# A change to a kernel

A Trainium2 kernel in raw Bass. Each change is traced through the code before it is run; then its result is given, and at the end why.

## The inputs

From the reference program:

~~~python
kernel_name = 'mk_conv_seq_d2_conv_nchw512_r2_78c13a'
~~~

The reference program's inputs, by name, type and shape:

~~~text
x: float32 [2, 256, 32, 32]
L0_conv_bn1_g: float32 [256]
L0_conv_bn1_b: float32 [256]
L0_conv_bn2_g: float32 [256]
L0_conv_bn2_b: float32 [256]
L0_conv_qw: float32 [8, 32, 32]
L0_conv_kw: float32 [8, 32, 32]
L0_conv_vw: float32 [8, 32, 32]
L0_conv_out_w: float32 [256, 256]
L0_conv_out_b: float32 [256]
L0_conv_off_dw_w: float32 [32, 1, 6, 6]
L0_conv_off_dw_b: float32 [32]
L0_conv_off_pw_w: float32 [2, 32]
L0_conv_cpb_w1: float32 [2, 64]
L0_conv_cpb_b1: float32 [64]
L0_conv_cpb_w2: float32 [64, 64]
L0_conv_cpb_b2: float32 [64]
L0_conv_cpb_w3: float32 [64, 1]
L0_conv_cpb_b3: float32 [1]
L0_conv_mlp_w1: float32 [1024, 256]
L0_conv_mlp_b1: float32 [1024]
L0_conv_mlp_w2: float32 [256, 1024]
L0_conv_mlp_b2: float32 [256]
L1_conv_W_qkv: float32 [256, 768]
L1_conv_b_qkv: float32 [768]
L1_conv_W_out: float32 [256, 256]
L1_conv_b_out: float32 [256]
~~~

## The kernel

This version passes the check below. Parts that the changes do not touch are left out, as marked.

~~~python
import concourse.bass as bass
from concourse import mybir
from contextlib import ExitStack
import numpy as np
P = 128
B, C, H, W = 2, 256, 32, 32
N = H * W
CT = C // P
T = B * CT
NH, D = 8, 32
G = B * NH
HP = P // D
KD = 8
J = KD * KD
FT = 4 * C // P
TAPS, STRIDE = 6, 4
PADW, PADR = W + 2, 36
CH = 64
HALF = N // 2
NK = N // P
BN_INV = 1.0 / float(np.sqrt(np.float32(1.0 + 1e-5)))
SCALE = D ** -0.5
CHUNKS, STEPS = 8, 64
PARTS_S = [0, 0, 1, 1, 0, 2]
PARTS_W = [0, 1, 0, 1, 2, 0]
NR = len(PARTS_S)
ROWS = 4 * NR + 3
RING = 4
AHEAD2 = 3
AHEAD1 = AHEAD2 + RING
LOG_MAX = 1.5
Q_STACK = [[0, 0, 1, 1], [0, 2, 1, 2]]
K_STACK = [[0, 1, 0, 1], [2, 0, 2, 1]]
VEC = {}
_at = 0
for _n, _w in [("bn1_g", 2), ("bn1_b", 2), ("bn2_g", 2), ("bn2_b", 2), ("out_b", 2), ("mlp_b2", 2), ("b_out", 2),
# ... lines 37 to 40 left out
NVEC = _at
def build(nc, d, out):
    fp32, bf16, fp16, fp32r = mybir.dt.float32, mybir.dt.bfloat16, mybir.dt.float16, mybir.dt.float32r
    i32 = mybir.dt.int32
    ALU, ACT, AX = mybir.AluOpType, mybir.ActivationFunctionType, mybir.AxisListType
    ctx = ExitStack()
    with ctx:
        def sb(name, shape, dt=fp32):
            return ctx.enter_context(nc.sbuf_tensor(name, shape, dt))
        def sem(name):
            return ctx.enter_context(nc.semaphore(name))
        def dram(name, shape, dt):
            return nc.dram_tensor(name, shape, dt, kind="Internal").ap()
        grid_d = dram("grid_d", [2 * G, J], fp32)
        s_d = dram("s_d", [3, 2, G, J * W], bf16)
        w1_d = dram("w1_d", [3, 3, CH], bf16)
        q_d = dram("q_d", [3, G * D, N], bf16)
        k_d = dram("k_d", [3, G * D, N], bf16)
        vec = sb("vec", [P, NVEC])
        ident = sb("ident", [P, P])
        gridj = sb("gridj", [2 * G, J])
        gridq = sb("gridq", [2 * G, W])
        X = sb("X", [P, T, N])
        XN = sb("XN", [P, T, N])
# ... lines 65 to 67 left out
        vw = sb("vw", [P, CT, P])
# ... lines 69 to 94 left out
        BT = sb("BT", [P, G, HALF])
        big = sb("big", [P, 12, N])
        kvs = sb("kvs", [P, T, J])
        ks = sb("ks", [P, T, J])
        vs = sb("vs", [J, T, P])
        mv = [sb(f"mv{i}", [P, N], bf16) for i in range(2)]
        gb = m1[:, :, :]
        hx = m2[:, 0:4, :].rearrange("p a b -> p (a b)")
        h1h, h1l = sb("h1h", [P, RING, HALF], fp32r), sb("h1l", [P, RING, HALF], fp32r)
# ... lines 104 to 110 left out
        s3 = BT[0:2 * G, 12:16, :].rearrange("p a b -> p (a b)")
        xnT = big[:, 0:4, :]
        wsm = big[:, 4:12, :]
        att = [big[0:J, i, :] for i in (0, 1)]
        prob = [big[:, 10 + i // 2, HALF * (i % 2):HALF * (i % 2 + 1)] for i in range(4)]
        ao = big[:, 2:6, :]
        hm = big[:, 6:10, :].rearrange("p a b -> p (a b)").rearrange("p (f n) -> p f n", f=FT)
        spt = [gb[0:2 * G, 0, :].bitcast(bf16), gb[0:2 * G, 1, :].bitcast(bf16), m2[0:2 * G, 0:4, :].rearrange("p a b -> p (a b)").bitcast(bf16)]
        ps = ctx.enter_context(nc.psum_tensor("ps", [P, 8 * 512], fp32))
        def bank(i, n=1):
            return ps[:, 512 * i:512 * (i + n)]
        z1 = [bank(i) for i in (0, 1, 5, 6)]
        z2 = [bank(i) for i in (2, 3)]
        def v(name, i=0, n=1):
            a = VEC[name][0] + i
            return vec[:, a:a + n]
# ... lines 127 to 135 left out
        ws_ready, kv_ready, kv_saved, k_ready, v_ready, k_saved, v_saved = (
            sem(x) for x in ("ws_ready", "kv_ready", "kv_saved", "k_ready", "v_ready", "k_saved", "v_saved"))
# ... lines 138 to 144 left out
        shifted, exped, normed, aT_ready, aT_saved, o_ready, o_saved = (
            sem(x) for x in ("shifted", "exped", "normed", "aT_ready", "aT_saved", "o_ready", "o_saved"))
        y_ready, x1_ready, xn2_ready, hid_ready, hid_saved, m_ready, x2_ready = (
            sem(x) for x in ("y_ready", "x1_ready", "xn2_ready", "hid_ready", "hid_saved", "m_ready", "x2_ready"))
        p_ready, f_ready, f_hi, f_res, f_mid, f_lo = (
            sem(x) for x in ("p_ready", "f_ready", "f_hi", "f_res", "f_mid", "f_lo"))
        parts_out = [sem("parts_out0"), sem("parts_out1")]
        max_done, rec_done = sem("max_done"), sem("rec_done")
        vv_ready, vv_saved = sem("vv_ready"), sem("vv_saved")
        st_in = [sem("st_in0"), sem("st_in1")]
        sc_ready, mx_ready, pr_ready, pT_ready, pTa_saved, pTd_saved, oo_ready, oo_saved = (
            sem(x) for x in ("sc_ready", "mx_ready", "pr_ready", "pT_ready", "pTa_saved", "pTd_saved", "oo_ready", "oo_saved"))
        rT_ready, rT_saved, fin_ready, fin_saved, stored = (
            sem(x) for x in ("rT_ready", "rT_saved", "fin_ready", "fin_saved", "stored"))
        V = big[:, 0:4, :].rearrange("p a b -> p (a b)").rearrange("p (j n d) -> p j n d", j=NK, n=G)
        RES = big[:, 4:8, :].rearrange("p a b -> p (a b)").rearrange("p (i n d) -> p i n d", i=NK, n=G)
        rT = XN
        PR = [big[:, 8, :], big[:, 9, :]]
        PTS = [big[:, 10, :], big[:, 11, :]]
        F = [BT[:, 0:2, :].rearrange("p a b -> p (a b)"), BT[:, 2:4, :].rearrange("p a b -> p (a b)")]
        R = [BT[:, 4:6, :].rearrange("p a b -> p (a b)"), BT[:, 6:8, :].rearrange("p a b -> p (a b)")]
        part = [[BT[:, 8 + 3 * i + a, :].bitcast(bf16) for a in range(3)] for i in range(2)]
        QS = [[BT[:, 4 * i + a, :].bitcast(bf16) for a in range(2)] for i in range(2)]
        KS = [[BT[:, 4 * i + 2 + a, :].bitcast(bf16) for a in range(2)] for i in range(2)]
        amax = [sb(f"amax{i}", [P, 1]) for i in range(2)]
        aneg = [sb(f"aneg{i}", [P, 1]) for i in range(2)]
        asum = [sb(f"asum{i}", [P, 1]) for i in range(4)]
        arec = [sb(f"arec{i}", [P, 1]) for i in range(2)]
# ... lines 173 to 176 left out
        def _(sp):
# ... lines 178 to 219 left out
            sp.dma_start(gb[:, :, :].rearrange("p a b -> p (a b)"),
                         grid_d.rearrange("a b -> (a b)").partition_broadcast(P)).then_inc(grid_in, 16)
            sp.wait_ge(ws_ready, NK)
            sp.wait_ge(q_copied, T)
            for dst, src, n in ((outw, "out_wT", CT), (m1, "m1T", CT), (m2, "m2T", FT), (wqkv, "wqkv", CT), (wout, "wout", CT)):
                sp.dma_start(dst[:, :, :], d[src].rearrange("(t p) n -> p t n", p=P)).then_inc(ld_late, 16)
            sp.dma_start(bv[:, :, :], d["bv"].partition_broadcast(P)).then_inc(ld_late, 16)
            for n in range(2 * T):
                which, t = n // T, n % T
                dst = (q_d, k_d)[which]
                for a, s in enumerate((f_hi, f_mid, f_lo)):
                    sp.wait_ge(s, n + 1)
                    sp.dma_start(dst[a, P * t:P * (t + 1), :], part[n % 2][a]).then_inc(parts_out[n % 2], 16)
            def load_head(i, n):
                for st in range(2):
                    for r in range(HP):
                        sp.dma_start(QS[i][st][D * r:D * (r + 1), :],
                                     q_d[Q_STACK[st][r], bass.ds(n * D, D), :]).then_inc(st_in[i], 16)
                        sp.dma_start(KS[i][st][D * r:D * (r + 1), :],
                                     k_d[K_STACK[st][r], bass.ds(n * D, D), :]).then_inc(st_in[i], 16)
            for i in range(2):
                sp.wait_ge(parts_out[i], 48 * T)
            load_head(0, 0)
            load_head(1, 1)
            with sp.Fori(0, G // 2 - 1) as k:
                sp.wait_ge(sc_ready, 16 * k + 8)
                load_head(0, 2 * k + 2)
                sp.wait_ge(sc_ready, 16 * k + 16)
                load_head(1, 2 * k + 3)
            for n in range(T):
                for hf in range(2):
                    sp.wait_ge(fin_saved, 2 * n + hf + 1)
                    sp.dma_start(out_v[:, n // CT, n % CT, HALF * hf:HALF * (hf + 1)],
                                 X[:, n, HALF * hf:HALF * (hf + 1)]).then_inc(stored, 16)
            sp.wait_ge(stored, 16 * 2 * T)
        @block.gpsimd
        def _(pool):
            for m in (qw[:, :, :], kw[:, :, :], vw[:, :, :], w2T[:, :], w2bd[:, :], wl1[:, :],
                      qpad[:, :, :], pwl[:, :, :, :], sy[:, :, :, :]):
                pool.memset(m, 0.0).then_inc(cleared, 1)
            pool.wait_ge(ld_vec, 64)
            for g in range(G + 1):
                pool.tensor_copy(sx[:, g, :, :], v("one_rows").unsqueeze(2).to_broadcast((P, CHUNKS, W))).then_inc(cleared, 1)
            def spread(i, g, jj):
                shape = (P, H, W)
                pool.tensor_tensor(mv[i][:, :].rearrange("p (a b) -> p a b", a=H),
                                   sx[:, g, jj, :].unsqueeze(1).to_broadcast(shape),
                                   sy[:, g, jj, :].unsqueeze(2).to_broadcast(shape), ALU.add).then_inc(mv_ready, 1)
            pool.wait_ge(q_saved, 2 * T)
            pool.wait_ge(xT_ready, 2 * T)
            for t in range(T):
                row = PADR * t + 1
                pool.tensor_copy(XN[:, t, :].rearrange("p (a b) -> p a b", b=W), qpad[:, row:row + H, 1:1 + W]).then_inc(q_copied, 1)
            pool.wait_ge(s_in, 16 * 4 * NR)
            def low2(m):
                if m % RING != RING - 1:
                    pool.tensor_tensor(h2l[m % RING], h2[m % RING], h2h[m % RING], ALU.subtract).then_inc(h2l_pool, 1)
            spread(0, 0, 0)
            spread(1, 0, 1)
            for m in range(AHEAD2):
                pool.wait_ge(h2h_ready, m + 1)
                low2(m)
            with pool.Fori(0, G) as g:
                for m in range(AHEAD2, STEPS + AHEAD2):
                    if m % RING != RING - 1:
                        pool.wait_ge(h2h_ready, STEPS * g + m + 1)
                        low2(m)
                    if m % 8 == 5:
                        c = m // 8 + 2
                        pool.wait_ge(z1_ready, STEPS * g + 8 * (c - 1))
                        spread(c % 2, g + c // CHUNKS, c % CHUNKS)
        @block.scalar
        def _(act):
            act.dma_start(w1s[:, :], d["cw1"]).then_inc(ld_w1, 16)
            act.wait_ge(scales_ready, 1)
            for t in range(T):
                act.wait_ge(ld_x[t // CT], 16)
                act.activation(XN[:, t, :], X[:, t, :], ACT.Identity, scale=sc[:, t % CT:t % CT + 1],
                               bias=v("bn1_b", t % CT)).then_inc(xn_ready, 1)
            for r in range(2 * T):
                act.wait_ge(xT_ready, r + 1)
                act.activation(xnT[:, r // 2, HALF * (r % 2):HALF * (r % 2 + 1)], bank(r), ACT.Identity).then_inc(xT_saved, 1)
            act.wait_ge(conv_ready, 1)
            act.activation(gel[:, :, :], conv[:, :, :], ACT.Gelu, bias=v("dw_b")).then_inc(gelu_ready, 1)
# ... lines 304 to 310 left out
            for i in range(NK + 1):
                dst, src, pixel = (hx[:, :], gb[:, 0, :], v("px")) if i == 0 else (wsm[:, i - 1, :], gb[:, 1, :], v("py", i - 1))
                act.activation(dst, src, ACT.Abs, scale=-1.0, bias=pixel).then_inc(abs_ready, 1)
                act.wait_ge(abs_ready, i + 1)
                act.activation(dst, dst, ACT.Relu, scale=-1.0, bias=1.0).then_inc(hat_ready, 1)
            act.wait_ge(kv_ready, 1)
            act.activation(kvs[:, :, :], bank(1)[:, 0:T * J].rearrange("p (t j) -> p t j", t=T), ACT.Identity).then_inc(kv_saved, 1)
            act.wait_ge(k_ready, 1)
            act.activation(ks[:, :, :], bank(2)[:, 0:T * J].rearrange("p (t j) -> p t j", t=T), ACT.Identity,
                           scale=SCALE).then_inc(k_saved, 1)
            act.wait_ge(v_ready, 1)
            act.activation(vs[:, :, :], ps[0:J, 512 * 3:512 * 4].rearrange("p (t o) -> p t o", t=T), ACT.Identity).then_inc(v_saved, 1)
            def high1(m):
                act.activation(h1h[:, m % RING, :], z1[m % RING], ACT.Relu).then_inc(h1h_ready, 1)
            def relu2(m):
                act.activation(h2[m % RING], z2[m % 2], ACT.Relu, bias=cs[:, 9:10]).then_inc(h2_ready, 1)
            for m in range(RING):
                act.wait_ge(z1_ready, m + 1)
# ... lines 329 to 341 left out
            for g in range(G + 2):
                if g < G:
                    act.wait_ge(shifted, g + 1)
                    act.activation(prob[g % 4], prob[g % 4], ACT.Exp).then_inc(exped, 1)
                if g >= 2:
                    e = g - 2
                    act.wait_ge(aT_ready, e + 1)
                    act.activation(att[e % 2], ps[0:J, 1024:1024 + N], ACT.Identity).then_inc(aT_saved, 1)
                    if e % HP == HP - 1:
                        t = e // HP
                        act.wait_ge(o_ready, t + 1)
                        act.activation(ao[:, t, :], bank(4 + 2 * (t % 2), 2), ACT.Identity).then_inc(o_saved, 1)
            for n in range(T):
                for ct in range(CT):
                    b, hf = n // 2, n % 2
                    act.wait_ge(x1_ready, CT * n + ct + 1)
                    act.activation(XN[:, CT * b + ct, HALF * hf:HALF * (hf + 1)], X[:, CT * b + ct, HALF * hf:HALF * (hf + 1)],
                                   ACT.Identity, scale=sc[:, CT + ct:CT + ct + 1], bias=v("bn2_b", ct)).then_inc(xn2_ready, 1)
            for n in range(T):
                for f in range(FT):
                    act.wait_ge(hid_ready, FT * n + f + 1)
                    act.activation(hm[:, f, :], bank(f % 4), ACT.Gelu, bias=v("mlp_b1", f)).then_inc(hid_saved, 1)
            for n in range(2 * T):
                which, t = n // T, n % T
                i = n % 2
                act.wait_ge(p_ready, n + 1)
                if n >= 2:
                    act.wait_ge(f_lo, n - 1)
                    act.wait_ge(parts_out[i], 48 * (n // 2))
                act.activation(F[i], bank(2 * i, 2), ACT.Identity, bias=v(("bq", "bk")[which], t % CT)).then_inc(f_ready, 1)
                act.wait_ge(f_ready, n + 1)
                act.activation(part[i][0], F[i], ACT.Copy).then_inc(f_hi, 1)
                act.wait_ge(f_res, n + 1)
                act.activation(part[i][1], R[i], ACT.Copy).then_inc(f_mid, 1)
            with act.Fori(0, G // 2) as k:
                for u in range(16):
                    act.wait_ge(mx_ready, 16 * k + u + 1)
                    act.activation(PR[u % 2], bank(2 * (u % 2), 2), ACT.Exp, scale=SCALE, bias=aneg[u % 2][:, :],
                                   accum_out=asum[u % 4][:, :]).then_inc(pr_ready, 1)
                    act.wait_ge(pT_ready, 16 * k + u + 1)
                    act.activation(PTS[u % 2][:, 0:HALF], bank(4), ACT.Identity).then_inc(pTa_saved, 1)
            for n in range(2 * T):
                act.wait_ge(rT_ready, n + 1)
                act.activation(rT[:, n // 2, HALF * (n % 2):HALF * (n % 2 + 1)], bank(n % 4), ACT.Identity).then_inc(rT_saved, 1)
        @block.vector
        def _(dve):
            chain = [0]
            def link(ins):
                chain[0] += 1
                ins.then_inc(dve_chain, 1)
                dve.wait_ge(dve_chain, chain[0])
# ... lines 393 to 476 left out
            def low1(m):
                dve.scalar_tensor_tensor(h1l[:, m % RING, :], z1[m % RING], 0.0, h1h[:, m % RING, :].bitcast(fp32),
                                         ALU.max, ALU.subtract).then_inc(h1l_ready, 1)
            def high2(m):
                dve.tensor_copy(h2h[m % RING], h2[m % RING]).then_inc(h2h_ready, 1)
# ... lines 482 to 504 left out
            def normalise(e):
                pr = prob[e % 4].rearrange("p (i j) -> p i j", j=J)
                dve.wait_ge(exped, e + 1)
                link(dve.tensor_reduce(ssum[e % 2][:, :], pr, AX.X, ALU.add))
                link(dve.reciprocal(srec[e % 2][:, :], ssum[e % 2][:, :]))
                dve.tensor_tensor(pr, pr, srec[e % 2][:, :].unsqueeze(2).to_broadcast(shape), ALU.mult).then_inc(normed, 1)
# ... lines 511 to 529 left out
            for n in range(T):
                b, hf = n // 2, n % 2
                for ct in range(CT):
# ... lines 533 to 535 left out
                    dve.wait_ge(xn2_ready, r + 1)
                    dve.scalar_tensor_tensor(xs, bank(4 + r % 4), v("mlp_b2", ct), xs, ALU.add, ALU.add).then_inc(x2_ready, 1)
            for n in range(2 * NK):
                b, jt = n // NK, n % NK
                dve.wait_ge(vv_ready, n + 1)
                dve.tensor_tensor(V[:, jt, NH * b:NH * (b + 1), :], bank(4 + n % 4)[:, 0:C].rearrange("p (n d) -> p n d", d=D),
                                  bv[:, :, :], ALU.add).then_inc(vv_saved, 1)
            for n in range(2 * T):
                i = n % 2
                dve.wait_ge(f_hi, n + 1)
                dve.tensor_tensor(R[i], F[i], part[i][0], ALU.subtract).then_inc(f_res, 1)
                dve.wait_ge(f_mid, n + 1)
                dve.tensor_tensor(part[i][2], R[i], part[i][1], ALU.subtract).then_inc(f_lo, 1)
            dve.sem_inc(oo_saved, 1)
            with dve.Fori(0, G // 2) as k:
                def move(u):
                    dve.wait_ge(pT_ready, 16 * k + u + 1)
                    dve.tensor_copy(PTS[u % 2][:, HALF:N], bank(5)).then_inc(pTd_saved, 1)
                def norm(u):
                    dve.wait_ge(oo_ready, 16 * k + u + 1)
                    dve.reciprocal(arec[u % 2][:, :], asum[u % 4][:, :]).then_inc(rec_done, 1)
                    dve.wait_ge(rec_done, 16 * k + u + 1)
                    dve.tensor_scalar(RES[:, u % NK, 2 * k + u // NK, :], bank(6 + u % 2)[:, 0:D], arec[u % 2][:, :], None,
                                      ALU.mult).then_inc(oo_saved, 1)
                for u in range(16):
                    dve.wait_ge(sc_ready, 16 * k + u + 1)
                    dve.tensor_reduce(amax[u % 2][:, :], bank(2 * (u % 2), 2), AX.X, ALU.max).then_inc(max_done, 1)
                    dve.wait_ge(max_done, 16 * k + u + 1)
                    dve.tensor_scalar(aneg[u % 2][:, :], amax[u % 2][:, :], -SCALE, None, ALU.mult).then_inc(mx_ready, 1)
                    if u >= 1:
                        move(u - 1)
                    if u >= 2:
                        norm(u - 2)
                move(15)
                for u in (14, 15):
                    norm(u)
            for n in range(2 * T):
                b, ct, hf = n // 4, n // 2 % 2, n % 2
                xs = X[:, CT * b + ct, HALF * hf:HALF * (hf + 1)]
                dve.wait_ge(fin_ready, n + 1)
                dve.scalar_tensor_tensor(xs, bank(4 + n % 4), v("b_out", ct), xs, ALU.add, ALU.add).then_inc(fin_saved, 1)
        @block.tensor
        def _(pe):
            pe.wait_ge(bound_in, 1)
            pe.matmul(bank(0)[:, 0:1], w2l[:, :].bitcast(fp32), cs[:, 4:5], start=True, stop=True).then_inc(bound_ready, 1)
            pe.wait_ge(w2s_ready, 1)
            pe.wait_ge(ld_vec, 64)
# ... lines 583 to 614 left out
                last = pe.matmul(bank(2)[:, J * t:J * (t + 1)], kw[:, t % CT, :], kvs[:, t, :], start=True, stop=True)
            last.then_inc(k_ready, 1)
            for t in range(T):
                last = pe.matmul(ps[0:J, 512 * 3 + P * t:512 * 3 + P * (t + 1)], kvs[:, t, :], vw[:, t % CT, :], start=True, stop=True)
            last.then_inc(v_ready, 1)
            def layer1(m, g):
                c, q, hf = m // 8, m % 8 // 2, m % 2
                if m % 8 == 0:
                    pe.wait_ge(mv_ready, CHUNKS * g + c + 1)
                pe.matmul(z1[m % RING], wl1[32 * q:32 * q + ROWS, :], mv[c % 2][32 * q:32 * q + ROWS, HALF * hf:HALF * (hf + 1)],
                          start=True, stop=True).then_inc(z1_ready, 1)
            def layer2(m, g):
                pe.wait_ge(h1l_ready, STEPS * g + m + 1)
                pe.matmul(z2[m % 2], w2h[:, :], h1h[:, m % RING, :], start=True, stop=False)
                pe.matmul(z2[m % 2], w2h[:, :], h1l[:, m % RING, :], start=False, stop=False)
                pe.matmul(z2[m % 2], w2l[:, :], h1h[:, m % RING, :], start=False, stop=True).then_inc(z2_ready, 1)
            def layer3(m, g):
                c, q, hf = m // 8, m % 8 // 2, m % 2
                if m % RING == RING - 1:
                    pe.wait_ge(h2l_dve, STEPS // RING * g + (m + 1) // RING)
                else:
                    pe.wait_ge(h2l_pool, (STEPS - STEPS // RING) * g + m + 1 - (m + 1) // RING)
                a = P - 1 - (J * hf + 8 * q + c)
                pe.matmul(bank(4), w3s[:, a:a + P], h2h[m % RING], start=(m == 0), stop=False)
                return pe.matmul(bank(4), w3s[:, a:a + P], h2l[m % RING], start=False, stop=(m == STEPS - 1))
# ... lines 640 to 657 left out
            def sims(g):
                t, h = g // HP, g % HP
                if g >= 2:
                    pe.wait_ge(shifted, g - 1)
                for i in range(NK):
                    a = J * (i // 4)
                    pe.matmul(bank(g % 2)[:, J * i:J * (i + 1)], BT[:, g, P * (i % 4):P * (i % 4 + 1)], ident[:, a:a + J],
                              start=(i == 0), stop=False, skip_group_check=True)
                for i in range(NK):
                    last = pe.matmul(bank(g % 2)[:, J * i:J * (i + 1)], XN[D * h:D * (h + 1), t, P * i:P * (i + 1)],
                                     ks[D * h:D * (h + 1), t, :], start=False, stop=True, skip_group_check=True)
                last.then_inc(qk_ready, 1)
            pe.wait_ge(h1l_ready, STEPS * G + AHEAD1)
# ... lines 671 to 676 left out
            for g in range(G):
                t, h = g // HP, g % HP
                if g + 2 < G:
                    sims(g + 2)
                pe.wait_ge(normed, g + 1)
                for i in range(NK):
                    last = pe.transpose(ps[0:J, 1024 + P * i:1024 + P * (i + 1)], prob[g % 4][:, J * i:J * (i + 1)], ident[:, :])
                last.then_inc(aT_ready, 1)
                pe.wait_ge(aT_saved, g + 1)
                if h == 0 and t >= 2:
                    pe.wait_ge(o_saved, t - 1)
                for hf in range(2):
                    a = 512 * (4 + 2 * (t % 2) + hf)
                    last = pe.matmul(ps[D * h:D * (h + 1), a:a + HALF], vs[:, t, D * h:D * (h + 1)],
                                     att[g % 2][:, HALF * hf:HALF * (hf + 1)], start=True, stop=True)
                if h == HP - 1:
                    last.then_inc(o_ready, 1)
            pe.wait_ge(ld_late, 16 * 6)
# ... lines 695 to 728 left out
            for n in range(2 * NK):
                b, jt = n // NK, n % NK
                if n >= 4:
                    pe.wait_ge(vv_saved, n - 3)
                for kt in range(CT):
                    last = pe.matmul(bank(4 + n % 4)[:, 0:C], X[:, CT * b + kt, P * jt:P * (jt + 1)], wv[:, kt, 2, :],
                                     start=(kt == 0), stop=(kt == CT - 1))
                last.then_inc(vv_ready, 1)
            for n in range(2 * T):
                which, t = n // T, n % T
                b, mt = t // CT, t % CT
                if n >= 2:
                    pe.wait_ge(f_ready, n - 1)
                for hf in range(2):
                    for kt in range(CT):
                        last = pe.matmul(bank(2 * (n % 2) + hf), wv[:, kt, which, P * mt:P * (mt + 1)],
                                         X[:, CT * b + kt, HALF * hf:HALF * (hf + 1)], start=(kt == 0), stop=(kt == CT - 1))
                last.then_inc(p_ready, 1)
            def scores(u):
                i, it = u // NK, u % NK
                for jh in range(2):
                    for st in range(2):
                        last = pe.matmul(bank(2 * (u % 2) + jh), QS[i][st][:, P * it:P * (it + 1)],
                                         KS[i][st][:, HALF * jh:HALF * (jh + 1)], start=(st == 0), stop=(st == 1))
                last.then_inc(sc_ready, 1)
            def weigh(u, k):
                pe.wait_ge(pTa_saved, 16 * k + u + 1)
                pe.wait_ge(pTd_saved, 16 * k + u + 1)
                pe.wait_ge(oo_saved, 16 * k + max(u - 1, 0) + 1)
                for jt in range(NK):
                    last = pe.matmul(bank(6 + u % 2)[:, 0:D], PTS[u % 2][:, P * jt:P * (jt + 1)], V[:, jt, 2 * k + u // NK, :],
                                     start=(jt == 0), stop=(jt == NK - 1))
                last.then_inc(oo_ready, 1)
            pe.wait_ge(vv_saved, 2 * NK)
            pe.wait_ge(f_ready, 2 * T)
            with pe.Fori(0, G // 2) as k:
                pe.wait_ge(st_in[0], 256 * k + 256)
                scores(0)
                for u in range(16):
                    if u + 1 == NK:
                        pe.wait_ge(st_in[1], 256 * k + 256)
                    if u + 1 < 16:
                        if u >= 1:
                            pe.wait_ge(pr_ready, 16 * k + u)
                        scores(u + 1)
                    if u >= 1:
                        weigh(u - 1, k)
                    pe.wait_ge(pr_ready, 16 * k + u + 1)
                    for jt in range(NK):
                        last = pe.transpose(bank(4, 2)[:, P * jt:P * (jt + 1)], PR[u % 2][:, P * jt:P * (jt + 1)], ident[:, :])
                    last.then_inc(pT_ready, 1)
                weigh(15, k)
            pe.wait_ge(oo_saved, 16 * (G // 2) + 1)
            for n in range(2 * T):
                t, hf = n // 2, n % 2
                b, ct = t // CT, t % CT
# ... lines 785 to 800 left out
def kernel(**inputs):
# ... lines 802 to 807 left out
    def col(x):
        return x.reshape(-1, P).T
    def rep(x, n):
        return _np.tile(x, (n, 1))
    bqkv = a[L1 + "b_qkv"].reshape(NH, 3, D)
    part = _np.arange(P)
# ... lines 814 to 825 left out
    arrays = {
        "x": a["x"].reshape(B, C, N), "vecs": vecs, "ident": _np.eye(P, dtype=_np.float32),
        "gridj": _np.concatenate([_np.tile(j % KD, (G, 1)), _np.tile(j // KD, (G, 1))]).astype(_np.float32),
        "gridq": _np.tile(gq, (2 * G, 1)),
# ... lines 830 to 836 left out
    d = {k: nc.dram_tensor("in_" + k, v.shape, _mybir.dt.from_np(v.dtype), kind="ExternalInput").ap() for k, v in arrays.items()}
    out = nc.dram_tensor("out", (B, C, N), _mybir.dt.float32, kind="ExternalOutput").ap()
# ... lines 839 to 842 left out
~~~

## The check

Each version is built for the chip and then run in the instruction-level simulator with its race detector on. The run must end, and the outputs must be finite and agree with the reference within bounds. A version can fail by a data race, a semaphore race, a deadlock, NaN or inf, wrong values, a read of memory that it has not written, or a refusal by the build. The simulator fills memory that was never written with NaN and refuses most reads of bytes that still belong to an earlier tile.

## Change 1, to the kernel above

~~~diff
--- before.py
+++ after.py
@@ -29,8 +29,8 @@
 AHEAD2 = 3
 AHEAD1 = AHEAD2 + RING
 LOG_MAX = 1.5
-Q_STACK = [[0, 0, 1, 1], [0, 2, 1, 2]]
-K_STACK = [[0, 1, 0, 1], [2, 0, 2, 1]]
+Q_STACK, K_STACK = [0, 0, 1, 1], [0, 1, 0, 1]
+UNITS = 2 * NK
 VEC = {}
 _at = 0
 for _n, _w in [("bn1_g", 2), ("bn1_b", 2), ("bn2_g", 2), ("bn2_b", 2), ("out_b", 2), ("mlp_b2", 2), ("b_out", 2),
@@ -54,8 +54,8 @@
         grid_d = dram("grid_d", [2 * G, J], fp32)
         s_d = dram("s_d", [3, 2, G, J * W], bf16)
         w1_d = dram("w1_d", [3, 3, CH], bf16)
-        q_d = dram("q_d", [3, G * D, N], bf16)
-        k_d = dram("k_d", [3, G * D, N], bf16)
+        q_d = dram("q_d", [2, G * D, N], fp32)
+        k_d = dram("k_d", [2, G * D, N], fp32)
         vec = sb("vec", [P, NVEC])
         ident = sb("ident", [P, P])
         gridj = sb("gridj", [2 * G, J])
@@ -96,7 +96,7 @@
         big = sb("big", [P, 12, N])
         kvs = sb("kvs", [P, T, J])
         ks = sb("ks", [P, T, J])
-        vs = sb("vs", [J, T, P])
+        vs = sb("vs", [P, T, P])
         mv = [sb(f"mv{i}", [P, N], bf16) for i in range(2)]
         gb = m1[:, :, :]
         hx = m2[:, 0:4, :].rearrange("p a b -> p (a b)")
@@ -111,7 +111,7 @@
         s3 = BT[0:2 * G, 12:16, :].rearrange("p a b -> p (a b)")
         xnT = big[:, 0:4, :]
         wsm = big[:, 4:12, :]
-        att = [big[0:J, i, :] for i in (0, 1)]
+        att = [big[:, 0, HALF * i:HALF * (i + 1)] for i in (0, 1)]
         prob = [big[:, 10 + i // 2, HALF * (i % 2):HALF * (i % 2 + 1)] for i in range(4)]
         ao = big[:, 2:6, :]
         hm = big[:, 6:10, :].rearrange("p a b -> p (a b)").rearrange("p (f n) -> p f n", f=FT)
@@ -146,26 +146,30 @@
             sem(x) for x in ("shifted", "exped", "normed", "aT_ready", "aT_saved", "o_ready", "o_saved"))
         y_ready, x1_ready, xn2_ready, hid_ready, hid_saved, m_ready, x2_ready = (
             sem(x) for x in ("y_ready", "x1_ready", "xn2_ready", "hid_ready", "hid_saved", "m_ready", "x2_ready"))
-        p_ready, f_ready, f_hi, f_res, f_mid, f_lo = (
-            sem(x) for x in ("p_ready", "f_ready", "f_hi", "f_res", "f_mid", "f_lo"))
+        p_ready, f_hi, f_lo = (sem(x) for x in ("p_ready", "f_hi", "f_lo"))
         parts_out = [sem("parts_out0"), sem("parts_out1")]
         max_done, rec_done = sem("max_done"), sem("rec_done")
         vv_ready, vv_saved = sem("vv_ready"), sem("vv_saved")
         st_in = [sem("st_in0"), sem("st_in1")]
-        sc_ready, mx_ready, pr_ready, pT_ready, pTa_saved, pTd_saved, oo_ready, oo_saved = (
-            sem(x) for x in ("sc_ready", "mx_ready", "pr_ready", "pT_ready", "pTa_saved", "pTd_saved", "oo_ready", "oo_saved"))
+        sc_ready, mx_ready, pr_ready, pT_ready, pTh_ready, pTl_ready, oo_ready, oo_saved = (
+            sem(x) for x in ("sc_ready", "mx_ready", "pr_ready", "pT_ready", "pTh_ready", "pTl_ready", "oo_ready", "oo_saved"))
+        v_split, o_sum, o_done = sem("v_split"), sem("o_sum"), sem("o_done")
         rT_ready, rT_saved, fin_ready, fin_saved, stored = (
             sem(x) for x in ("rT_ready", "rT_saved", "fin_ready", "fin_saved", "stored"))
         V = big[:, 0:4, :].rearrange("p a b -> p (a b)").rearrange("p (j n d) -> p j n d", j=NK, n=G)
+        V3 = BT[:, 0:12, :].rearrange("p a b -> p (a b)").bitcast(bf16).rearrange("p (j n a d) -> p j n a d", j=NK, n=G, a=3)
+        VR = big[:, 4:8, :].rearrange("p a b -> p (a b)").rearrange("p (j n d) -> p j n d", j=NK, n=G)
         RES = big[:, 4:8, :].rearrange("p a b -> p (a b)").rearrange("p (i n d) -> p i n d", i=NK, n=G)
         rT = XN
         PR = [big[:, 8, :], big[:, 9, :]]
-        PTS = [big[:, 10, :], big[:, 11, :]]
-        F = [BT[:, 0:2, :].rearrange("p a b -> p (a b)"), BT[:, 2:4, :].rearrange("p a b -> p (a b)")]
-        R = [BT[:, 4:6, :].rearrange("p a b -> p (a b)"), BT[:, 6:8, :].rearrange("p a b -> p (a b)")]
-        part = [[BT[:, 8 + 3 * i + a, :].bitcast(bf16) for a in range(3)] for i in range(2)]
-        QS = [[BT[:, 4 * i + a, :].bitcast(bf16) for a in range(2)] for i in range(2)]
-        KS = [[BT[:, 4 * i + 2 + a, :].bitcast(bf16) for a in range(2)] for i in range(2)]
+        PTH = [big[:, 10, HALF * i:HALF * (i + 1)].bitcast(fp16) for i in range(2)]
+        PTL = [big[:, 11, HALF * i:HALF * (i + 1)].bitcast(fp16) for i in range(2)]
+        part = [[BT[:, 4 * i + 2 * a:4 * i + 2 * a + 2, :].rearrange("p a b -> p (a b)").bitcast(fp32r) for a in range(2)]
+                for i in range(2)]
+        QS = [h1h[:, 2 * i:2 * i + 2, :].rearrange("p a b -> p (a b)") for i in range(2)]
+        KS = [h1l[:, 2 * i:2 * i + 2, :].rearrange("p a b -> p (a b)") for i in range(2)]
+        O3 = [BT[:, 12, 96 * i:96 * (i + 1)] for i in range(2)]
+        OS = [BT[:, 13, 32 * i:32 * (i + 1)] for i in range(2)]
         amax = [sb(f"amax{i}", [P, 1]) for i in range(2)]
         aneg = [sb(f"aneg{i}", [P, 1]) for i in range(2)]
         asum = [sb(f"asum{i}", [P, 1]) for i in range(4)]
@@ -227,25 +231,23 @@
             for n in range(2 * T):
                 which, t = n // T, n % T
                 dst = (q_d, k_d)[which]
-                for a, s in enumerate((f_hi, f_mid, f_lo)):
-                    sp.wait_ge(s, n + 1)
-                    sp.dma_start(dst[a, P * t:P * (t + 1), :], part[n % 2][a]).then_inc(parts_out[n % 2], 16)
+                for a, ready in enumerate((f_hi, f_lo)):
+                    sp.wait_ge(ready, n + 1)
+                    sp.dma_start(dst[a, P * t:P * (t + 1), :], part[n % 2][a].bitcast(fp32)).then_inc(parts_out[n % 2], 16)
             def load_head(i, n):
-                for st in range(2):
-                    for r in range(HP):
-                        sp.dma_start(QS[i][st][D * r:D * (r + 1), :],
-                                     q_d[Q_STACK[st][r], bass.ds(n * D, D), :]).then_inc(st_in[i], 16)
-                        sp.dma_start(KS[i][st][D * r:D * (r + 1), :],
-                                     k_d[K_STACK[st][r], bass.ds(n * D, D), :]).then_inc(st_in[i], 16)
+                for r in range(HP):
+                    sp.dma_start(QS[i][D * r:D * (r + 1), :].bitcast(fp32), q_d[Q_STACK[r], bass.ds(n * D, D), :]).then_inc(st_in[i], 16)
+                    sp.dma_start(KS[i][D * r:D * (r + 1), :].bitcast(fp32), k_d[K_STACK[r], bass.ds(n * D, D), :]).then_inc(st_in[i], 16)
             for i in range(2):
-                sp.wait_ge(parts_out[i], 48 * T)
+                sp.wait_ge(parts_out[i], 32 * T)
             load_head(0, 0)
             load_head(1, 1)
             with sp.Fori(0, G // 2 - 1) as k:
-                sp.wait_ge(sc_ready, 16 * k + 8)
+                sp.wait_ge(sc_ready, UNITS * k + NK)
                 load_head(0, 2 * k + 2)
-                sp.wait_ge(sc_ready, 16 * k + 16)
+                sp.wait_ge(sc_ready, UNITS * k + 2 * NK)
                 load_head(1, 2 * k + 3)
+            sp.sem_inc(st_in[0], 16 * 2 * HP)
             for n in range(T):
                 for hf in range(2):
                     sp.wait_ge(fin_saved, 2 * n + hf + 1)
@@ -288,6 +290,14 @@
                         c = m // 8 + 2
                         pool.wait_ge(z1_ready, STEPS * g + 8 * (c - 1))
                         spread(c % 2, g + c // CHUNKS, c % CHUNKS)
+            pool.wait_ge(v_split, 1)
+            pool.sem_inc(o_done, 2)
+            with pool.Fori(0, G // 2) as k:
+                for i in range(UNITS):
+                    pool.wait_ge(oo_saved, UNITS * k + i + 3)
+                    pool.tensor_tensor(OS[i % 2], O3[i % 2][:, 0:D], O3[i % 2][:, D:2 * D], ALU.add).then_inc(o_sum, 1)
+                    pool.wait_ge(o_sum, UNITS * k + i + 1)
+                    pool.tensor_tensor(RES[:, i % NK, 2 * k + i // NK, :], OS[i % 2], O3[i % 2][:, 2 * D:3 * D], ALU.add).then_inc(o_done, 1)
         @block.scalar
         def _(act):
             act.dma_start(w1s[:, :], d["cw1"]).then_inc(ld_w1, 16)
@@ -319,7 +329,7 @@
             act.activation(ks[:, :, :], bank(2)[:, 0:T * J].rearrange("p (t j) -> p t j", t=T), ACT.Identity,
                            scale=SCALE).then_inc(k_saved, 1)
             act.wait_ge(v_ready, 1)
-            act.activation(vs[:, :, :], ps[0:J, 512 * 3:512 * 4].rearrange("p (t o) -> p t o", t=T), ACT.Identity).then_inc(v_saved, 1)
+            act.activation(vs[:, :, :], bank(3).rearrange("p (t o) -> p t o", t=T), ACT.Identity).then_inc(v_saved, 1)
             def high1(m):
                 act.activation(h1h[:, m % RING, :], z1[m % RING], ACT.Relu).then_inc(h1h_ready, 1)
             def relu2(m):
@@ -346,7 +356,7 @@
                 if g >= 2:
                     e = g - 2
                     act.wait_ge(aT_ready, e + 1)
-                    act.activation(att[e % 2], ps[0:J, 1024:1024 + N], ACT.Identity).then_inc(aT_saved, 1)
+                    act.activation(att[e % 2], bank(2 + e % 2), ACT.Identity).then_inc(aT_saved, 1)
                     if e % HP == HP - 1:
                         t = e // HP
                         act.wait_ge(o_ready, t + 1)
@@ -367,19 +377,30 @@
                 act.wait_ge(p_ready, n + 1)
                 if n >= 2:
                     act.wait_ge(f_lo, n - 1)
-                    act.wait_ge(parts_out[i], 48 * (n // 2))
-                act.activation(F[i], bank(2 * i, 2), ACT.Identity, bias=v(("bq", "bk")[which], t % CT)).then_inc(f_ready, 1)
-                act.wait_ge(f_ready, n + 1)
-                act.activation(part[i][0], F[i], ACT.Copy).then_inc(f_hi, 1)
-                act.wait_ge(f_res, n + 1)
-                act.activation(part[i][1], R[i], ACT.Copy).then_inc(f_mid, 1)
+                    act.wait_ge(parts_out[i], 32 * (n // 2))
+                act.activation(part[i][0], bank(2 * i, 2), ACT.Identity, bias=v(("bq", "bk")[which], t % CT)).then_inc(f_hi, 1)
+            def exps(u):
+                act.activation(PR[u % 2], bank(2 * (u % 2), 2), ACT.Exp, scale=SCALE, bias=aneg[u % 2][:, :],
+                               accum_out=asum[u % 4][:, :]).then_inc(pr_ready, 1)
+            def highT(u):
+                act.activation(PTH[u % 2], bank(4, 2), ACT.Copy).then_inc(pTh_ready, 1)
+            act.wait_ge(v_split, 1)
+            act.sem_inc(oo_saved, 2)
+            for u in range(2):
+                act.wait_ge(mx_ready, u + 1)
+                exps(u)
+            act.wait_ge(pT_ready, 1)
+            highT(0)
             with act.Fori(0, G // 2) as k:
-                for u in range(16):
-                    act.wait_ge(mx_ready, 16 * k + u + 1)
-                    act.activation(PR[u % 2], bank(2 * (u % 2), 2), ACT.Exp, scale=SCALE, bias=aneg[u % 2][:, :],
-                                   accum_out=asum[u % 4][:, :]).then_inc(pr_ready, 1)
-                    act.wait_ge(pT_ready, 16 * k + u + 1)
-                    act.activation(PTS[u % 2][:, 0:HALF], bank(4), ACT.Identity).then_inc(pTa_saved, 1)
+                for i in range(UNITS):
+                    act.wait_ge(mx_ready, UNITS * k + i + 3)
+                    exps(i + 2)
+                    act.wait_ge(pT_ready, UNITS * k + i + 2)
+                    highT(i + 1)
+                    act.wait_ge(oo_ready, UNITS * k + i + 1)
+                    act.wait_ge(rec_done, UNITS * k + i + 1)
+                    act.wait_ge(o_done, UNITS * k + i + 1)
+                    act.activation(O3[i % 2], bank(6 + i % 2)[:, 0:3 * D], ACT.Copy, scale=arec[i % 2][:, :]).then_inc(oo_saved, 1)
             for n in range(2 * T):
                 act.wait_ge(rT_ready, n + 1)
                 act.activation(rT[:, n // 2, HALF * (n % 2):HALF * (n % 2 + 1)], bank(n % 4), ACT.Identity).then_inc(rT_saved, 1)
@@ -541,34 +562,39 @@
                 dve.tensor_tensor(V[:, jt, NH * b:NH * (b + 1), :], bank(4 + n % 4)[:, 0:C].rearrange("p (n d) -> p n d", d=D),
                                   bv[:, :, :], ALU.add).then_inc(vv_saved, 1)
             for n in range(2 * T):
+                which, t = n // T, n % T
                 i = n % 2
                 dve.wait_ge(f_hi, n + 1)
-                dve.tensor_tensor(R[i], F[i], part[i][0], ALU.subtract).then_inc(f_res, 1)
-                dve.wait_ge(f_mid, n + 1)
-                dve.tensor_tensor(part[i][2], R[i], part[i][1], ALU.subtract).then_inc(f_lo, 1)
-            dve.sem_inc(oo_saved, 1)
+                dve.scalar_tensor_tensor(part[i][1], bank(2 * i, 2), v(("bq", "bk")[which], t % CT), part[i][0].bitcast(fp32),
+                                         ALU.add, ALU.subtract).then_inc(f_lo, 1)
+            for i in range(2):
+                dve.wait_ge(parts_out[i], 32 * T)
+            dve.wait_ge(vv_saved, 2 * NK)
+            link(dve.tensor_copy(V3[:, :, :, 0, :], V))
+            link(dve.tensor_tensor(VR, V, V3[:, :, :, 0, :], ALU.subtract))
+            link(dve.tensor_copy(V3[:, :, :, 1, :], VR))
+            link(dve.tensor_tensor(V3[:, :, :, 2, :], VR, V3[:, :, :, 1, :], ALU.subtract))
+            dve.sem_inc(v_split, 1)
+            def maxes(u, done):
+                dve.tensor_reduce(amax[u % 2][:, :], bank(2 * (u % 2), 2), AX.X, ALU.max).then_inc(max_done, 1)
+                dve.wait_ge(max_done, done)
+                dve.tensor_scalar(aneg[u % 2][:, :], amax[u % 2][:, :], -SCALE, None, ALU.mult).then_inc(mx_ready, 1)
+            def lowT(u):
+                dve.tensor_tensor(PTL[u % 2], bank(4, 2), PTH[u % 2], ALU.subtract).then_inc(pTl_ready, 1)
+            for u in range(2):
+                dve.wait_ge(sc_ready, u + 1)
+                maxes(u, u + 1)
+            dve.wait_ge(pTh_ready, 1)
+            lowT(0)
             with dve.Fori(0, G // 2) as k:
-                def move(u):
-                    dve.wait_ge(pT_ready, 16 * k + u + 1)
-                    dve.tensor_copy(PTS[u % 2][:, HALF:N], bank(5)).then_inc(pTd_saved, 1)
-                def norm(u):
-                    dve.wait_ge(oo_ready, 16 * k + u + 1)
-                    dve.reciprocal(arec[u % 2][:, :], asum[u % 4][:, :]).then_inc(rec_done, 1)
-                    dve.wait_ge(rec_done, 16 * k + u + 1)
-                    dve.tensor_scalar(RES[:, u % NK, 2 * k + u // NK, :], bank(6 + u % 2)[:, 0:D], arec[u % 2][:, :], None,
-                                      ALU.mult).then_inc(oo_saved, 1)
-                for u in range(16):
-                    dve.wait_ge(sc_ready, 16 * k + u + 1)
-                    dve.tensor_reduce(amax[u % 2][:, :], bank(2 * (u % 2), 2), AX.X, ALU.max).then_inc(max_done, 1)
-                    dve.wait_ge(max_done, 16 * k + u + 1)
-                    dve.tensor_scalar(aneg[u % 2][:, :], amax[u % 2][:, :], -SCALE, None, ALU.mult).then_inc(mx_ready, 1)
-                    if u >= 1:
-                        move(u - 1)
-                    if u >= 2:
-                        norm(u - 2)
-                move(15)
-                for u in (14, 15):
-                    norm(u)
+                for i in range(UNITS):
+                    dve.wait_ge(sc_ready, UNITS * k + i + 3)
+                    dve.wait_ge(pr_ready, UNITS * k + i + 1)
+                    maxes(i + 2, UNITS * k + i + 3)
+                    dve.wait_ge(oo_saved, UNITS * k + i + 1)
+                    dve.reciprocal(arec[i % 2][:, :], asum[i % 4][:, :]).then_inc(rec_done, 1)
+                    dve.wait_ge(pTh_ready, UNITS * k + i + 2)
+                    lowT(i + 1)
             for n in range(2 * T):
                 b, ct, hf = n // 4, n // 2 % 2, n % 2
                 xs = X[:, CT * b + ct, HALF * hf:HALF * (hf + 1)]
@@ -615,7 +641,9 @@
                 last = pe.matmul(bank(2)[:, J * t:J * (t + 1)], kw[:, t % CT, :], kvs[:, t, :], start=True, stop=True)
             last.then_inc(k_ready, 1)
             for t in range(T):
-                last = pe.matmul(ps[0:J, 512 * 3 + P * t:512 * 3 + P * (t + 1)], kvs[:, t, :], vw[:, t % CT, :], start=True, stop=True)
+                for i in range(2):
+                    last = pe.matmul(bank(3)[J * i:J * (i + 1), P * t:P * (t + 1)], kvs[:, t, :], vw[:, t % CT, :],
+                                     start=True, stop=True)
             last.then_inc(v_ready, 1)
             def layer1(m, g):
                 c, q, hf = m // 8, m % 8 // 2, m % 2
@@ -659,12 +687,11 @@
                 t, h = g // HP, g % HP
                 if g >= 2:
                     pe.wait_ge(shifted, g - 1)
+                for i in range(4):
+                    pe.transpose(bank(g % 2)[:, P * i:P * (i + 1)], BT[:, g, P * i:P * (i + 1)], ident[:, :])
                 for i in range(NK):
-                    a = J * (i // 4)
-                    pe.matmul(bank(g % 2)[:, J * i:J * (i + 1)], BT[:, g, P * (i % 4):P * (i % 4 + 1)], ident[:, a:a + J],
-                              start=(i == 0), stop=False, skip_group_check=True)
-                for i in range(NK):
-                    last = pe.matmul(bank(g % 2)[:, J * i:J * (i + 1)], XN[D * h:D * (h + 1), t, P * i:P * (i + 1)],
+                    c = P * (i % 4) + J * (i // 4)
+                    last = pe.matmul(bank(g % 2)[:, c:c + J], XN[D * h:D * (h + 1), t, P * i:P * (i + 1)],
                                      ks[D * h:D * (h + 1), t, :], start=False, stop=True, skip_group_check=True)
                 last.then_inc(qk_ready, 1)
             pe.wait_ge(h1l_ready, STEPS * G + AHEAD1)
@@ -679,16 +706,16 @@
                 if g + 2 < G:
                     sims(g + 2)
                 pe.wait_ge(normed, g + 1)
-                for i in range(NK):
-                    last = pe.transpose(ps[0:J, 1024 + P * i:1024 + P * (i + 1)], prob[g % 4][:, J * i:J * (i + 1)], ident[:, :])
+                for i in range(4):
+                    last = pe.transpose(bank(2 + g % 2)[:, P * i:P * (i + 1)], prob[g % 4][:, P * i:P * (i + 1)], ident[:, :])
                 last.then_inc(aT_ready, 1)
                 pe.wait_ge(aT_saved, g + 1)
                 if h == 0 and t >= 2:
                     pe.wait_ge(o_saved, t - 1)
                 for hf in range(2):
                     a = 512 * (4 + 2 * (t % 2) + hf)
-                    last = pe.matmul(ps[D * h:D * (h + 1), a:a + HALF], vs[:, t, D * h:D * (h + 1)],
-                                     att[g % 2][:, HALF * hf:HALF * (hf + 1)], start=True, stop=True)
+                    last = pe.matmul(ps[D * h:D * (h + 1), a:a + HALF], vs[J * hf:J * (hf + 1), t, D * h:D * (h + 1)],
+                                     att[g % 2][J * hf:J * (hf + 1), :], start=True, stop=True)
                 if h == HP - 1:
                     last.then_inc(o_ready, 1)
             pe.wait_ge(ld_late, 16 * 6)
@@ -738,47 +765,52 @@
                 which, t = n // T, n % T
                 b, mt = t // CT, t % CT
                 if n >= 2:
-                    pe.wait_ge(f_ready, n - 1)
+                    pe.wait_ge(f_lo, n - 1)
                 for hf in range(2):
                     for kt in range(CT):
                         last = pe.matmul(bank(2 * (n % 2) + hf), wv[:, kt, which, P * mt:P * (mt + 1)],
                                          X[:, CT * b + kt, HALF * hf:HALF * (hf + 1)], start=(kt == 0), stop=(kt == CT - 1))
                 last.then_inc(p_ready, 1)
             def scores(u):
-                i, it = u // NK, u % NK
+                i, it = u // NK % 2, u % NK
                 for jh in range(2):
-                    for st in range(2):
-                        last = pe.matmul(bank(2 * (u % 2) + jh), QS[i][st][:, P * it:P * (it + 1)],
-                                         KS[i][st][:, HALF * jh:HALF * (jh + 1)], start=(st == 0), stop=(st == 1))
+                    last = pe.matmul(bank(2 * (u % 2) + jh), QS[i][:, P * it:P * (it + 1)], KS[i][:, HALF * jh:HALF * (jh + 1)],
+                                     start=True, stop=True)
                 last.then_inc(sc_ready, 1)
+            def turn(u):
+                for jt in range(NK):
+                    last = pe.transpose(bank(4, 2)[:, P * jt:P * (jt + 1)], PR[u % 2][:, P * jt:P * (jt + 1)], ident[:, :])
+                last.then_inc(pT_ready, 1)
             def weigh(u, k):
-                pe.wait_ge(pTa_saved, 16 * k + u + 1)
-                pe.wait_ge(pTd_saved, 16 * k + u + 1)
-                pe.wait_ge(oo_saved, 16 * k + max(u - 1, 0) + 1)
                 for jt in range(NK):
-                    last = pe.matmul(bank(6 + u % 2)[:, 0:D], PTS[u % 2][:, P * jt:P * (jt + 1)], V[:, jt, 2 * k + u // NK, :],
-                                     start=(jt == 0), stop=(jt == NK - 1))
+                    for pT in (PTH, PTL):
+                        last = pe.matmul(bank(6 + u % 2)[:, 0:3 * D], pT[u % 2][:, P * jt:P * (jt + 1)],
+                                         V3[:, jt, 2 * k + u // NK, :, :].rearrange("p a d -> p (a d)"),
+                                         start=(jt == 0 and pT is PTH), stop=(jt == NK - 1 and pT is PTL))
                 last.then_inc(oo_ready, 1)
-            pe.wait_ge(vv_saved, 2 * NK)
-            pe.wait_ge(f_ready, 2 * T)
+            pe.wait_ge(v_split, 1)
+            pe.wait_ge(f_lo, 2 * T)
+            pe.wait_ge(st_in[0], 16 * 2 * HP)
+            scores(0)
+            scores(1)
+            pe.wait_ge(pr_ready, 1)
+            turn(0)
             with pe.Fori(0, G // 2) as k:
-                pe.wait_ge(st_in[0], 256 * k + 256)
-                scores(0)
-                for u in range(16):
-                    if u + 1 == NK:
-                        pe.wait_ge(st_in[1], 256 * k + 256)
-                    if u + 1 < 16:
-                        if u >= 1:
-                            pe.wait_ge(pr_ready, 16 * k + u)
-                        scores(u + 1)
-                    if u >= 1:
-                        weigh(u - 1, k)
-                    pe.wait_ge(pr_ready, 16 * k + u + 1)
-                    for jt in range(NK):
-                        last = pe.transpose(bank(4, 2)[:, P * jt:P * (jt + 1)], PR[u % 2][:, P * jt:P * (jt + 1)], ident[:, :])
-                    last.then_inc(pT_ready, 1)
-                weigh(15, k)
-            pe.wait_ge(oo_saved, 16 * (G // 2) + 1)
+                for i in range(UNITS):
+                    if i + 2 == NK:
+                        pe.wait_ge(st_in[1], 16 * 2 * HP * (k + 1))
+                    if i + 2 == UNITS:
+                        pe.wait_ge(st_in[0], 16 * 2 * HP * (k + 2))
+                    pe.wait_ge(pr_ready, UNITS * k + i + 1)
+                    scores(i + 2)
+                    pe.wait_ge(pr_ready, UNITS * k + i + 2)
+                    pe.wait_ge(pTh_ready, UNITS * k + i + 1)
+                    pe.wait_ge(pTl_ready, UNITS * k + i + 1)
+                    turn(i + 1)
+                    pe.wait_ge(oo_saved, UNITS * k + i + 1)
+                    weigh(i, k)
+            pe.wait_ge(o_done, UNITS * (G // 2) + 2)
+            pe.wait_ge(pTl_ready, UNITS * (G // 2) + 1)
             for n in range(2 * T):
                 t, hf = n // 2, n % 2
                 b, ct = t // CT, t % CT
~~~

### Trace

1. Hunks in diff order.
 - Stacks: Q=[0,0,1,1], K=[0,1,0,1]; UNITS=16. q_d/k_d become two fp32 parts. vs grows to 128 partitions; att becomes two 512-column halves of big row 0.
 - Semaphores: f_ready, f_res, f_mid, pTa/pTd removed; pTh, pTl, v_split, o_sum, o_done added. Views V3, VR, PTH, PTL, part, QS/KS (on h1h/h1l), O3, OS.
 - SP: two part stores per n, 8 DMAs per head, new `sp.sem_inc(st_in[0], 16 * 2 * HP)`.
 - Pool: sums O3 into RES. ACT: vs, att, part 0, skewed exp/highT/O3 loop. DVE: part 1, V split, skewed loop.
 - PE: vs on two row halves, sims by transposes, aT in bank 2+g%2, fp32r scores, turn/weigh, end waits.

2. Part views. part[i] covers BT rows 4i..4i+3, each part 2 rows = 1024 floats, matching bank(2i,2). ACT at n=2 waits f_lo>=1 and parts_out[0]>=32, which are n=0's two stores; n=2's stores need f_hi>=3, so no later store can fill that wait. DVE writes part 1 after f_hi, which is behind the same ACT waits. PE reuses the bank after f_lo>=n-1, and DVE reads it only after ACT. Its scalar_tensor_tensor has one PSUM tensor input. Closed.

3. V3. 12*512*4 B = 24576 B = 12288 bf16 = 8*16*3*32. DVE waits parts_out[i]>=32*4=128: four n per i, 32 each, so 128 is the full total. VR (big rows 4-7) overlaps hm; DVE has seen vv_ready, behind the PE matmuls that read hm, and matmuls complete in program order. Each split op is followed by link's wait, so the bare `sem_inc(v_split, 1)` comes after completed writes. Closed.

4. vs/att layout. Score block i now sits at c = 128*(i%4)+64*(i//4). Block 5 sits at 192..255; transpose chunk 1 puts it in rows 64-127, columns 128-255, which is half 1. PE pairs vs rows 64hf.. with att rows 64hf.., both written by ACT. The two row tiles write different banks. Values and layout agree with BT's chunking (block i in columns P*(i%4), identity offset J*(i//4)). aT_saved protects bank 2+g%2. Closed.

5. sims accumulation. Before, one matmul with `start=(i == 0)` opened the bank and the rest used False. Now `for i in range(4): pe.transpose(bank(g % 2)[:, P * i:...` is followed by matmuls with start=False. Do all four column blocks keep their written bits? The loop's turn() overwrites banks 4,5 every unit without passing a flag, so a 4-byte `pe.transpose` without a flag has to overwrite. If it does so through first_mm, the Trainium skill's PSUM page says each such write clears bits for the whole 2 KiB bank on its quadrants. After transpose 3, only columns 384-511 would have bits, so the matmuls for blocks 0-2 and 4-6 would replace the position bias instead of adding to it. That gives finite, wrong attention. The transpose builder's default flag is not printed, so this remains a strong but conditional fault.

6. Main loop, banks and buffers, k=0.
 - i=0: PE waits pr_ready>=1, scores(2) into banks 0 and 1; pr_ready>=2, pTh>=1, pTl>=1, turn(1); oo_saved>=1 (preset 2), weigh(0).
 - ACT i=0: mx>=3, exps(2) into PR[0], whose reader turn(0) was covered by pT_ready>=1; pT>=2, highT(1); then O3[0] after oo_ready>=1, rec_done>=1, o_done>=1.
 - DVE i=0: sc>=3, pr>=1, maxes(2), oo_saved>=1, reciprocal, pTh>=2, lowT(1).
 - i=8: highT(9) overwrites PTH[1], read by weigh(7) and lowT(7). pT_ready>=10 is turn(9), issued after weigh(7) and after pTl>=9. O3[0] rewrite needs o_done>=9, that is units 0-6. arec[0] rewrite needs oo_saved>=9, units 0-6. asum[2], rewritten by exps(10), was read by reciprocal(6), covered by rec_done>=8.
 - k=7,i=15: exps(17), turn(16), lowT(16) run as surplus; end waits o_done>=130 = 2+128 and pTl>=129 match totals.
 No cycle appears: the presets of 2 break it. Pool touches only SBUF, and its dependent adds have the o_sum wait. Closed.

7. weigh operands: PTH/PTL fp16 as stationary, V3 bf16 moving, N=96 in one bank, start only at jt=0 with PTH. The Trainium skill does not say whether mixed 16-bit types are refused; no printed line settles it.

8. QS/KS reuse. load_head(0,2k+2) is issued at sc_ready>=16k+8, when head 2k's scores are finished; load_head(1,2k+3) at 16k+16. The old h1h/h1l readers precede f_hi/f_lo. Memory is safe if the arrival waits are exact.

9. st_in counts. Each head load is 8 DMAs = 128. st_in[1] at i=6: 128(k+1), and the next load is issued only after sc_ready>=16k+16. Exact. st_in[0] at i=14: 128(k+2). For k=0, 256 means loads of heads 0 and 2; the next load needs sc_ready>=24, later than this wait. Exact for k=0..5.

10. Now the last trips. SP's Fori has 7 trips, so DMA increments total 8*128=1024. For k=7, PE waits 128*9=1152, supplied by the bare `sem_inc`; without it PE would hang. Is that increment ordered after PE's previous wait, 128*8=1024 at k=6,i=14?

11. Before that wait PE has issued 2+96+14=112 scores. SP's last trip waits sc_ready>=104, issues load_head(0,14), waits sc_ready>=112, issues load_head(1,15), then executes the sem_inc. The value 112 is available while PE still stands at st_in[0]>=1024, since scores number 113 lies behind it. SP never waits for load_head(0,14) to land. So st_in[0] can be 896 plus 128 from the sem_inc with none of head 14's rows present, and PE's wait passes. The DMA page's warning applies: only the full increment of the awaited transfers proves landing, and here another increment can fill it. scores(16) could then read QS[0]/KS[0] while DMAs write them. Eight units usually give the DMAs time, but nothing orders them.

12. Weighing: the wait for 1024 can be met by DMA completions or by the surplus SP increment. This order gap is in the program on any timing and would be reported during the run, before outputs are compared. The step 5 bias loss would show as wrong values at the end and depends on an unseen default. An ordering check that misses the increment would leave that one. The forecast is a semaphore race on st_in[0], with wrong values as runner-up.

Verdict before the run: it fails with a semaphore race (chance of passing: 14 in 100).

### Result

The version failed with a semaphore race.

~~~text
SemaphoreRace: PE (I-5241) waits for semaphore $180 st_in0 >= 1024, which can be met by SP (I-220) (incremented it to 912), SP (I-221) (incremented it to 928), SP (I-222) (incremented it to 944), SP (I-227) (incremented it to 960), SP (I-228) (incremented it to 976), SP (I-229) (incremented it to 992), SP (I-230) (incremented it to 1008), SP (I-231) (incremented it to 1024) and also by SP (I-257) (incremented it to 1152): on hardware the wait may pass after either.
~~~

## Trying a fix

Step 11 found this fault. The message's 1024 is PE's wait at k=6, i=14; SP (I-220) to (I-231) carry st_in0 from 912 to 1024, and SP (I-257) is the bare `sem_inc`, reaching 1152. It must follow the arrivals that the wait counts.

~~~diff
--- before.py
+++ after.py
@@ -248,4 +248,5 @@
                 sp.wait_ge(sc_ready, UNITS * k + 2 * NK)
                 load_head(1, 2 * k + 3)
+            sp.wait_ge(st_in[0], 16 * 2 * HP * (G // 2))
             sp.sem_inc(st_in[0], 16 * 2 * HP)
             for n in range(T):
~~~

The eight loads of slot 0 give exactly 8 * 128 = 1024, so SP passes the new wait only once all have landed, and its increment cannot stand in for one. Those DMAs need nothing from PE after issue, so no cycle arises, and PE's last wait for 1152 is still fed. The main risk is step 5: if a transpose clears its bank's written bits, wrong values now show. That default is not printed, so a pass is likely but not sure. Chance of passing: 70 in 100.

The patched version gave wrong values.

~~~text
output 0 (2, 256, 32, 32): relative error 3.071e-01 (under 2e-2 is asked for); farthest at (1, 149, 17, 11): 6.953824996948242 for 3.6692776679992676
~~~

### A second try, on top of the first

The race on st_in0 is gone, and the fault it hid, step 5's, now shows. The message gives only the error and the farthest element, pixel 32 * 17 + 11 = 555, in score block 4, columns 64 to 127 of its bank. In `sims` four transposes lay the bias into one bank. If each clears the bank's written bits, as the values suggest, only columns 384 to 511 keep them after i=3. The q·k matmuls with `start=False` then replace the bias in blocks 0-2 and 4-6 and add to it only in 3 and 7. This repair clears once and sets the bits of all four chunks. A full-width matmul against `ident` gives the same layout, with `start=(i == 0)`. The transposes in the later attention feed no accumulation and stay.

~~~diff
--- before.py
+++ after.py
@@ -690,5 +690,6 @@
                     pe.wait_ge(shifted, g - 1)
                 for i in range(4):
-                    pe.transpose(bank(g % 2)[:, P * i:P * (i + 1)], BT[:, g, P * i:P * (i + 1)], ident[:, :])
+                    pe.matmul(bank(g % 2)[:, P * i:P * (i + 1)], BT[:, g, P * i:P * (i + 1)], ident[:, :],
+                              start=(i == 0), stop=False, skip_group_check=True)
                 for i in range(NK):
                     c = P * (i % 4) + J * (i // 4)
~~~

Chunk 0 clears the bank's bits; chunks 1 to 3 find theirs clear, overwrite and set them. All 512 columns then hold bias with set bits, so each of the eight q·k matmuls adds. The product BT-chunk transposed times identity equals the transpose, as in the kernel before the change. No semaphore, bank or buffer changes. What remains is a second numeric fault in the split attention, whose layouts, counts and operand pairs were recounted without finding one. Chance of passing: 88 in 100.

The patched version passed the check.

The last run confirms that both faults are gone; the patched version was not run on a chip. The first patch was not seen to pass alone. Together they cure: SP's bare increment now follows head 14's landing, and one matmul clears the bank. SP stops at one more wait before the increment. The bias in `sims` is no longer laid by transposes, though it still takes four instructions instead of the former eight.

## Why change 1 failed

A wait on a semaphore proves a landing only if no other increment can stand in for the awaited transfers. An increment that the wait did not count is safe when it is ordered after the wait, or after the increments that the wait counted. The DMA page of the Trainium skill gives the ground: only the full count of the awaited transfers shows that the data has landed. Before the change `st_in[0]` had no bare increment, and each next load was held behind the scores that follow PE's wait.

The second fault has its own rule, from the skill's PSUM page: a `first_mm` write clears the written bits of the whole 2 KiB bank on its quadrants, and a later matmul without it overwrites where the bit is clear. Before the change, only the matmul with `start=(i == 0)` opened the bank.

A chip can be harmed: if the DMAs are late, `scores(16)` reads QS[0] and KS[0] while head 14 is still arriving. No run shown here met that damage.

The trace in hindsight. Step 11 decided the first result: 112 scores issued, 896 plus 128 making 1024, and the surplus increment ordered after neither PE's wait nor the increments it counted.

Step 5 rested on the unseen default of `pe.transpose`, and the runs bear it out. With the race gone the values were wrong, and changing only those transposes to matmuls with one `start` made the version pass. That each transpose cleared the bank's bits is still read from the values, since the builder is not printed. Step 12 named both faults, in the order in which they showed.

Step 7's fp16 with bf16 `weigh` pairing was neither refused by the build nor wrong in value: the patched version keeps it and passed.

To carry over. When a bare increment stands in for a last load that never comes, check that it is ordered after the consumer's previous wait on that semaphore or after the increments which that wait counts, and not only that the total is right. When transposes replace the matmuls that open an accumulation, check what each does to the written bits of the whole bank.
